# A change to a kernel

A Trainium2 kernel in Tile for eight cores. Each change is traced through the code before it is run; then its result is given, and at the end why.

## The inputs

From the reference program:

~~~python
kernel_name = 'mk_prb_d1_jaxref_r8_367c42'
_drawn_inputs = setup_float32
def setup_float32(seed: int=0):
    np.random.seed(seed)
    _w = jnp.asarray
    def _L0_attn_setup():
        import jax, jax.numpy as jnp
        import numpy as np
        EMBED_DIM = 128
        NUM_HEADS = 16
        D_K = EMBED_DIM // NUM_HEADS
        B, T = (4, 256)
        key = jax.random.key(0)
        k_x, k_wqkv, k_wo = jax.random.split(key, 3)
        x = jax.random.normal(k_x, (B, T, EMBED_DIM), dtype=jnp.float32)
        std = np.sqrt(2.0 / EMBED_DIM).astype(np.float32)
        W_qkv = jax.random.normal(k_wqkv, (EMBED_DIM, 3 * EMBED_DIM), dtype=jnp.float32) * std
        b_qkv = jnp.zeros((3 * EMBED_DIM,), dtype=jnp.float32)
        W_o = jax.random.normal(k_wo, (EMBED_DIM, EMBED_DIM), dtype=jnp.float32) * std
        b_o = jnp.zeros((EMBED_DIM,), dtype=jnp.float32)
        return {'x': x, 'W_qkv': W_qkv, 'b_qkv': b_qkv, 'W_o': W_o, 'b_o': b_o}
    _L0_attn_in = _L0_attn_setup()
    def _L0_ffn_setup():
        import jax, jax.numpy as jnp
        import numpy as np
        B, S, D, F, E, K = (2, 256, 128, 256, 8, 2)
        key = jax.random.key(0)
        ks = jax.random.split(key, 5)
        scale = 0.02
        return {'x': jax.random.normal(ks[0], (B, S, D), dtype=jnp.float32), 'Wg': jax.random.normal(ks[1], (E, D), dtype=jnp.float32) * scale, 'W1': jax.random.normal(ks[2], (E, F, D), dtype=jnp.float32) * scale, 'W2': jax.random.normal(ks[3], (E, F, D), dtype=jnp.float32) * scale, 'W3': jax.random.normal(ks[4], (E, D, F), dtype=jnp.float32) * scale}
    _L0_ffn_in = _L0_ffn_setup()
    _d = {'L0_attn_x': _L0_attn_in['x'], 'L0_attn_W_qkv': _L0_attn_in['W_qkv'], 'L0_attn_b_qkv': _L0_attn_in['b_qkv'], 'L0_attn_W_o': _L0_attn_in['W_o'], 'L0_attn_b_o': _L0_attn_in['b_o'], 'L0_ffn_Wg': _L0_ffn_in['Wg'], 'L0_ffn_W1': _L0_ffn_in['W1'], 'L0_ffn_W2': _L0_ffn_in['W2'], 'L0_ffn_W3': _L0_ffn_in['W3']}
    _x0 = _d['L0_attn_x']
    _d['L0_attn_x'] = jax.random.normal(jax.random.fold_in(jax.random.key(0), 1), (4, 512, 128), dtype=_x0.dtype)
    del _x0
    return _d
def setup_float32(seed=0):
    import zlib
    import numpy as np
    out = dict(_drawn_inputs(seed))
    spreads = {'L0_attn_b_qkv': (0.0, 0.1), 'L0_attn_b_o': (0.0, 0.345)}
    factors = {'L0_ffn_Wg': 8.0, 'L0_ffn_W1': 8.0, 'L0_ffn_W2': 8.0, 'L0_ffn_W3': 8.0}
    for name, (base, spread) in spreads.items():
        noise = np.random.default_rng([zlib.crc32(name.encode()), seed]).standard_normal(out[name].shape)
        drawn = base * np.exp(spread * noise) if base else spread * noise
        out[name] = jnp.asarray(drawn.astype(out[name].dtype))
    for name, factor in factors.items():
        out[name] = (out[name] * factor).astype(out[name].dtype)
    return out
def setup_inputs():
    return {k: jnp.asarray(v).astype(jnp.bfloat16) for k, v in setup_float32(0).items()}
~~~

## The kernel

This version passes the check below. Lines that stand in the diff are not repeated here, as marked.

~~~python
import ml_dtypes
import numpy as np
import concourse.bass as bass
from concourse import mybir
from concourse.kernels.custom_comms.operand import get_peer_info
from concourse.libnrt import ArmIdentity, TRN2_NUM_CORES_PER_NODE
BF = mybir.dt.bfloat16
F32 = mybir.dt.float32
I32 = mybir.dt.int32
ACT = mybir.ActivationFunctionType
ALU = mybir.AluOpType
AX = mybir.AxisListType
ENG = mybir.EngineType
T, D, H, DK, E, F = 512, 128, 16, 8, 8, 256
NEG = -1.0e30
SCALE = float(DK) ** -0.5
SUM_LO, SUM_HI = 1.0e-18, 1.0e18
N_ARMS = 4 * TRN2_NUM_CORES_PER_NODE
def input_shard_spec():
    every = ("core_a", "core_b", "hbm")
    return {
        "L0_attn_x": (("core_a", "core_b"), None, None),
        "L0_ffn_W1": (every, None, None),
        "L0_ffn_W2": (every, None, None),
        "L0_ffn_W3": (every, None, None),
    }
def _chip(arm):
    first = int(arm) // 8 * 8
    cores = [ArmIdentity(k, n=N_ARMS) for k in range(first, first + 8)]
    return [c.pa for c in sorted(cores, key=lambda c: c.logical % 8)]
def _engines(src, dst):
# ... lines 32 to 39 stand in the diff
    keep = (k <= 2 * i + p).astype(np.float32).reshape(128, 128)
    q = np.arange(128)[:, None, None]
    k = np.arange(256)[None, None, :]
    tri = np.where(k > 2 * q + p, NEG, 0.0).astype(np.float32)
    cb = np.concatenate([keep, iota], axis=1)
    return cb, hmx, tri
def kernel(tc, ins, outs):
    nc = tc.nc
    x = ins["L0_attn_x"]
    wqkv, bqkv = ins["L0_attn_W_qkv"], ins["L0_attn_b_qkv"]
    wo, bo = ins["L0_attn_W_o"], ins["L0_attn_b_o"]
    wg, w1, w2, w3 = ins["L0_ffn_Wg"], ins["L0_ffn_W1"], ins["L0_ffn_W2"], ins["L0_ffn_W3"]
    out = outs[0]
    cb_np, hmx_np, tri_np = _constants()
    cb_d = nc.inline_tensor(cb_np.astype(ml_dtypes.bfloat16), name="const_cb")
    hmx_d = nc.inline_tensor(hmx_np.astype(ml_dtypes.bfloat16), name="const_hm")
    tri_d = nc.inline_tensor(tri_np.astype(ml_dtypes.bfloat16), name="const_tri")
    with (
        tc.sbuf_pool(name="sb", bufs=1) as sb,
        tc.psum_pool(name="ps", bufs=2) as ps,
        tc.psum_pool(name="ms", bufs=3) as ms,
        tc.psum_pool(name="ps1", bufs=1) as ps1,
        nc.allow_low_precision(reason="bf16 operands"),
    ):
        order = tc.manual_schedule(engines={ENG.PE, ENG.DVE, ENG.Activation, ENG.Pool})
# ... lines 65 to 71 stand in the diff
        wo_sb = sb.tile([128, D], BF, name="wo_sb")
        bo_sb = sb.tile([1, D], BF, name="bo_sb")
        tri = sb.tile([128, 2, 256], BF, name="tri")
        nc.sync.dma_start(out=x_sb[:, 0:2], in_=x[0, 0:256].rearrange("(j p) d -> p j d", p=128))
        nc.scalar.preload_act_table_set("natural_log_exp_and_others")
        nc.scalar.dma_start(out=wqkv_sb[:], in_=wqkv[:, :])
        nc.sync.dma_start(out=x_sb[:, 2:4], in_=x[0, 256:512].rearrange("(j p) d -> p j d", p=128))
        nc.sync.dma_start(out=hmx[:], in_=hmx_d[:, :, :])
        nc.sync.dma_start(out=wn[:, 0], in_=w1[0].rearrange("(p s) d -> p s d", s=2))
        nc.sync.dma_start(out=wn[:, 1], in_=w2[0].rearrange("(p s) d -> p s d", s=2))
        nc.sync.dma_start(out=wn[:, 2].rearrange("d s f -> d (s f)"), in_=w3[0])
        nc.sync.dma_start(out=cbt[:], in_=cb_d[:, :])
        nc.sync.dma_start(
            out=xq[:].rearrange("q a c d -> q a (c d)"), in_=x[0].rearrange("(a q c) d -> q a (c d)", a=2, c=2)
        )
        nc.sync.dma_start(out=wo_sb[:], in_=wo[:, :])
        nc.sync.dma_start(out=bo_sb[:], in_=bo[:].rearrange("(o d) -> o d", o=1))
        nc.sync.dma_start(out=tri[:], in_=tri_d[:, :, :])
        iota = cbt[:, 128:136]
        keep2 = cbt[:, 0:128].rearrange("k (p i) -> k p i", p=2)
        ident = sb.tile([128, 128], BF, name="ident")
        center = sb.tile([128, 128], BF, name="center")
        nc.vector.memset(ident[:], 0.0)
        nc.gpsimd.affine_select(
            out=ident[:], in_=ident[:], compare_op=ALU.not_equal, fill=1.0, base=0, pattern=[[-1, 128]],
            channel_multiplier=1,
        )
        zero = sb.tile([128, 512], BF, name="zero")
        nc.vector.memset(zero[:], 0.0)
        eps = sb.tile([128, 1], F32, name="eps")
        nc.vector.memset(eps[:], 1e-5)
        ones = sb.tile([128, 128], BF, name="ones")
        nc.vector.memset(ones[:], 1.0)
        pid = nc.vector.partition_id()
        par = nc.vector.snap(pid % 2, min_val=0, max_val=1)
        bqv = sb.tile([128, 2], BF, name="bqv")
        nc.gpsimd.dma_start(out=bqv[:], in_=bqkv.rearrange("(s p) -> p s", s=3)[:, 0::2])
        wg_sb = sb.tile([8, D], BF, name="wg_sb")
        nc.gpsimd.dma_start(out=wg_sb[:], in_=wg[:, :])
        P = sb.tile([128, 4, H, 4, 64], BF, name="P")
        vaug = sb.tile([128, 4, H, DK + 1], BF, name="vaug")
# ... lines 113 to 126 stand in the diff
        nc.gpsimd.memset(P[:, 1, :, 0, :], 0.0)
        bank = ps1.tile([128, 512], F32, name="bank")
        av = bank[:, 0:288].rearrange("p (a h d) -> p a h d", a=2, h=H)
        av0 = nc.tensor.matmul(
            bank[:], lhsT=zero[:, 0:128], rhs=zero[:], start=True, stop=False, skip_group_check=True,
        )
        def after(ins, first):
            tc.add_manual_dep(
                ins.ins, first.ins.name,
                mybir.DependencyInfo(mybir.DependencyClass.NoSync, mybir.DependencyReason.DATA),
                reason="psum group order",
            )
        def accumulate(dst, first, lhsT, rhs):
            m = nc.tensor.matmul(dst, lhsT=lhsT, rhs=rhs, start=False, stop=False, skip_group_check=True)
            after(m, first)
        def spin(n, w=224):
            for _ in range(n):
                accumulate(bank[:, 288 : 288 + w], av0, zero[:, 0:128], zero[:, 0:w])
        spin(7)
        st = sb.tile([128, 4, 6], F32, name="st")
        mv = sb.tile([128, 4, 2], F32, name="mv")
        lnv = sb.tile([128, 4], F32, name="lnv")
        rstd = sb.tile([128, 4], F32, name="rstd")
        rsb = sb.tile([128, 4], BF, name="rsb")
        def stats(a):
            for j in (2 * a, 2 * a + 1):
                nc.vector.bn_stats(st[:, j, :], x_sb[:, j, :])
            for j in (2 * a, 2 * a + 1):
                nc.vector.bn_aggr(mv[:, j, :], st[:, j, :])
        def inverse_std(a):
            two = slice(2 * a, 2 * a + 2)
            nc.scalar.activation(lnv[:, two], mv[:, two, 1], ACT.Ln, bias=eps[:])
            return two
        rT = sb.tile([128, 4, 128], BF, name="rT")
        xro = sb.tile([128, 2, 128], BF, name="xro")
        xoT = sb.tile([128, 2, 128], BF, name="xoT")
        rso = sb.tile([128, 2, 128], BF, name="rso")
        rsk = sb.tile([128, 2, 128], BF, name="rsk")
        wc = sb.tile([128, 384], BF, name="wc")
        wcq = ms.tile([128, 128], F32, name="wcq", tag="ms")
        rtp0 = ms.tile([128, 2, 128], BF, name="rtp0", tag="ms")
        rbp0 = ms.tile([128, 128], F32, name="rbp0", tag="ms")
        wck = ps.tile([128, 256], F32, name="wck", tag="sc")
        k0 = ps.tile([128, 256], F32, name="k0", tag="sc")
        def flip_x(a, dst):
            for f in range(2):
                nc.tensor.transpose(dst[:, f, :], x_sb[:, 2 * a + f, :], ident[:])
        def mine(dst, src):
            nc.vector.tensor_copy(
                dst.rearrange("p (f i) -> p f i", f=2).unsqueeze(3),
# ... lines 177 to 183 stand in the diff
        def bias_q(a):
            dst = qT[:, 128 * a : 128 * a + 128]
# ... lines 186 to 204 stand in the diff
                P[:, j, :, j, :], P[:, j, :, j, :], keep[:].unsqueeze(1).to_broadcast([128, H, 64]), op=ALU.mult
            )
        def attend(a, j):
            for h in range(H):
                accumulate(
                    av[:, a, h, :], av0, P[:, j, h, 2 * a : 2 * a + 2, :].rearrange("p t i -> p (t i)"),
                    vaug[:, j, h, :],
                )
        rs = sb.tile([128, 2, H], F32, name="rs")
        at = sb.tile([128, 2, H, DK], BF, name="at")
        good = sb.tile([128, 2, H], BF, name="good")
        def normalize():
            nc.vector.reciprocal(rs[:], av[:, :, :, DK])
            nc.vector.tensor_tensor(
                at[:], av[:, :, :, 0:DK], rs[:].unsqueeze(3).to_broadcast([128, 2, H, DK]), op=ALU.mult
            )
        atT = sb.tile([128, 2, 128], BF, name="atT")
        xr = sb.tile([128, 2, D], F32, name="xr")
        def turn():
            atp = ms.tile([128, 2, 128], BF, name="atp", tag="ms")
            for a in range(2):
                nc.tensor.transpose(atp[:, a, :], at[:, a, :, :].rearrange("p h d -> p (h d)"), ident[:])
            nc.vector.tensor_copy(atT[:], atp[:])
        def project():
            yo = ms.tile([128, 2, D], F32, name="yo", tag="ms")
            for a in range(2):
                nc.tensor.matmul(yo[:, a, :], lhsT=ones[0:1, :], rhs=bo_sb[:], start=True, stop=False)
                nc.tensor.matmul(yo[:, a, :], lhsT=bv[:], rhs=wo_sb[:], start=False, stop=False)
                nc.tensor.matmul(yo[:, a, :], lhsT=atT[:, a, :], rhs=wo_sb[:], start=False, stop=True)
            nc.vector.tensor_tensor(
                xr[:].unsqueeze(2), yo[:].unsqueeze(2), xq[:, :, bass.ds(par, 1), :], op=ALU.add
            )
        wgT = sb.tile([128, 8], BF, name="wgT")
        wgc = sb.tile([128, 2, 8], BF, name="wgc")
        gate = sb.tile([128, 2, 8], BF, name="gate")
        rsn = sb.tile([128, 2], F32, name="rsn")
        m8 = sb.tile([128, 2, 8], F32, name="m8")
        i8 = sb.tile([128, 2, 8], mybir.dt.uint32, name="i8")
        i8f = sb.tile([128, 2, 2], F32, name="i8f")
        dm = sb.tile([128, 2], F32, name="dm")
        e2 = sb.tile([128, 2], F32, name="e2")
        pr = sb.tile([128, 2, 2], F32, name="pr")
        pick = sb.tile([128, 2, 2, 8], F32, name="pick")
        rslo = sb.tile([128, 4], BF, name="rslo")
        def gating_scores():
            gps = ms.tile([128, 3, 8], F32, name="gps", tag="ms")
            for a in range(2):
                for k in range(2):
                    nc.tensor.matmul(gps[:, a, :], lhsT=xro[:, a, :], rhs=wgc[:, k, :], start=k == 0, stop=k == 1)
                for f in range(2):
                    for k, part in enumerate((rsb, rslo)):
                        nc.tensor.matmul(
                            gps[64 * f : 64 * f + 64, 2, a : a + 1], lhsT=selv[:],
                            rhs=part[:, 2 * a + f : 2 * a + f + 1], start=k == 0, stop=k == 1,
                        )
            return gps
        def gating_steps(gps):
            for a in range(2):
                nc.vector.max(m8[:, a, :], gps[:, a, :])
            nc.vector.tensor_copy(rsn[:], gps[:, 2, 0:2])
            yield
            nc.vector.tensor_tensor(dm[:], m8[:, :, 1], m8[:, :, 0], op=ALU.subtract)
            for a in range(2):
                nc.vector.max_index(i8[:, a, :], m8[:, a, :], gps[:, a, :])
            yield
            nc.vector.tensor_tensor(dm[:], dm[:], rsn[:], op=ALU.mult)
            nc.vector.tensor_copy(i8f[:], i8[:, :, 0:2])
            yield
        def gating_exp():
            nc.scalar.activation(e2[:], dm[:], ACT.Exp)
        def weight_steps():
            nc.vector.tensor_scalar(pr[:, :, 0], e2[:], 1.0, None, op0=ALU.add)
            nc.vector.tensor_tensor(
                pick[:], iota.unsqueeze(1).unsqueeze(1).to_broadcast([128, 2, 2, 8]),
                i8f[:].unsqueeze(3).to_broadcast([128, 2, 2, 8]), op=ALU.is_equal,
            )
            yield
            nc.vector.reciprocal(pr[:, :, 0], pr[:, :, 0])
            yield
            nc.vector.tensor_tensor(pr[:, :, 1], pr[:, :, 0], e2[:], op=ALU.mult)
            yield
            nc.vector.tensor_tensor(pick[:], pick[:], pr[:].unsqueeze(3).to_broadcast([128, 2, 2, 8]), op=ALU.mult)
            yield
            nc.vector.tensor_tensor(gate[:], pick[:, :, 0, :], pick[:, :, 1, :], op=ALU.add)
        xe = sb.tile([128, E, 2, 128], BF, name="xe")
        def gate_x(half):
            gb = ms.tile([128, 4, 2, 128], BF, name="gb", tag="ms")
            for n in range(4):
                for a in range(2):
                    e = 4 * half + n
                    nc.tensor.transpose(gb[:, n, a, :], gate[:, a, e : e + 1].to_broadcast([128, 128]), ident[:])
            nc.vector.tensor_tensor(
                xe[:, 4 * half : 4 * half + 4, :, :], gb[:], xoT[:].unsqueeze(1).to_broadcast([128, 4, 2, 128]),
                op=ALU.mult,
            )
        wt = sb.tile([128, 6, 128], BF, name="wt")
        wall = sb.tile([128, E, 6, 128], BF, name="wall")
        def flip_w(m):
            for s in range(2):
                blk = wn[:, m].rearrange("d s f -> d (s f)")[:, s::2] if m == 2 else wn[:, m, s, :]
                nc.tensor.transpose(wps[:, 2 * m + s, :], blk, ident[:])
        def exp_std(dst, two):
            nc.scalar.activation(dst[:, two], lnv[:, two], ACT.Exp, scale=-0.5)
        stats(0)
        flip_x(0, rtp0)
        spin(1)
        nc.tensor.matmul(wcq[:], lhsT=center[:], rhs=wqkv_sb[:, 0:128], start=True, stop=True)
        nc.tensor.matmul(wck[:], lhsT=center[:], rhs=wqkv_sb[:, 128:384], start=True, stop=True)
# ... lines 313 to 319 stand in the diff
        spin(1)
        rtp1 = ms.tile([128, 2, 128], BF, name="rtp1", tag="ms")
        flip_x(1, rtp1)
        for f in range(2):
            nc.tensor.matmul(
                rbp0[:, 64 * f : 64 * f + 64], lhsT=rsb[:, f : f + 1].to_broadcast([128, 128]), rhs=selv[:],
                start=True, stop=True,
            )
        stats(1)
        nc.scalar.copy(rT[:, 2:4, :], rtp1[:])
# ... lines 330 to 342 stand in the diff
        nc.tensor.matmul(k1[:], lhsT=wc[:, 128:256], rhs=rT[:, 2:4, :], start=True, stop=True)
# ... lines 344 to 388 stand in the diff
            for arm in tc.SwitchCoreId([ENG.Pool], n=N_ARMS):
                rank = arm.logical % 8
# ... lines 391 to 449 stand in the diff
                for s in range(2):
                    nc.tensor.matmul(
                        h1[:, n, s, :], lhsT=wall[:, 4 * quad + n, s, :], rhs=xoT[:, a, :], start=True, stop=True
                    )
            return h1
        def silu(h1, lo, hi):
            sl = sb.tile([128, hi - lo, 2, 128], BF, name="sl", bufs=6)
            nc.scalar.activation(sl[:], h1[:, lo:hi], ACT.Silu)
            return sl
        def second(a, pair):
            h2 = ms.tile([128, 2, 2, 128], F32, name="h2", tag="ms")
            for n in range(2):
                for s in range(2):
                    e = 2 * pair + n
                    nc.tensor.matmul(
                        h2[:, n, s, :], lhsT=wall[:, e, 2 + s, :], rhs=xe[:, e, a, :], start=True, stop=True
                    )
            return h2
        def hidden(sl, h2):
            hid = sb.tile([128, 2, 2, 128], BF, name="hid", bufs=8)
            nc.vector.tensor_tensor(hid[:], sl, h2[:], op=ALU.mult)
            return hid
        def third(a, pair, hid):
            for n in range(2):
                for s in range(2):
                    accumulate(accs[a], starts[a], hid[:, n, s, :], wall[:, 2 * pair + n, 4 + s, :])
        kept = {}
        def keep_second(a, pair):
# ... lines 478 to 543 stand in the diff
            cnt[0:1, 0:1], min_val=0, max_val=4096,
        )
        with tc.If(count < 2 * H * 128):
# ... lines 547 to 568 stand in the diff
                            nc.vector.tensor_copy(sm[:, 0, :], sf[:, 0, :])
                        nc.vector.tensor_tensor(
                            sm[:, a, :].unsqueeze(1), sf[:, a, :].unsqueeze(1),
                            tri[:, bass.ds(par, 1), :], op=ALU.add,
                        )
                        mx = sb.tile([128, 1], F32, name="mx", tag="mx")
                        nc.vector.tensor_reduce(
                            mx[:], sm[:, 0 : a + 1, :].rearrange("q a k -> q (a k)"), axis=AX.X, op=ALU.max
                        )
                        nc.vector.tensor_scalar(mx[:], mx[:], -1.0, None, op0=ALU.mult)
                        pf = sb.tile([128, 512], BF, name="pf", tag="pf")
                        nc.scalar.activation(
                            pf[:, 0 : 256 * (a + 1)],
                            sm[:, 0 : a + 1, :].rearrange("q a k -> q (a k)"), ACT.Exp, bias=mx[:],
                        )
                        pt = ps.tile([128, 4, 128], BF, name="pt", tag="sc")
                        for j in range(n):
                            nc.tensor.transpose(pt[:, j, :], pf[:, 128 * j : 128 * j + 128], ident[:])
                        pts = sb.tile([128, 4, 128], BF, name="pts", tag="pts")
                        nc.vector.tensor_copy(pts[:, 0:n, :], pt[:, 0:n, :])
                        avf = ps.tile([128, DK + 1], F32, name="avf", tag="sc")
# ... lines 590 to 602 stand in the diff
            project()
        o = sb.tile([128, 2, D], BF, name="o")
        for a in range(2):
            nc.vector.tensor_tensor(o[:, a, :], accs[a], xr[:, a, :], op=ALU.add)
        with tc.collective(
            replica_groups=[list(range(8))], shared_outs=[recv[:]], sems=1
        ) as cc:
            (arrived,) = cc.sems
            for arm in tc.SwitchCoreId([ENG.Pool], n=N_ARMS):
                rank = arm.logical % 8
                cores = _chip(arm)
                if rank:
                    peer = get_peer_info(arm.pa, cores[0])
                    for a in range(2):
                        cc.remote_dma(
                            recv[:, rank // 2, a, rank % 2, :], o[:, a, :], remote_sem=arrived,
                            pid=peer.peer_pid, routing_id=peer.peer_routing_id,
                            dma_engine_mask=peer.peer_dma_mask,
                        )
                else:
                    cc.wait_entry_barrier(synchronizes=[recv[:]])
                    cc.wait_inc(arrived, 2 * sum(_engines(c, arm.pa) for c in cores[1:]), acquire=[recv[:]])
        ov = out.rearrange("b (a q p) d -> q b a p d", a=2, p=2)
        nc.sync.dma_start(out=ov[:, 0, :, 0, :], in_=o[:])
        nc.scalar.dma_start(out=ov[:, 0, :, 1, :], in_=recv[:, 0, :, 1, :])
        nc.sync.dma_start(
            out=ov[:, 1:4].rearrange("q b a p d -> q (b a) (p d)"),
            in_=recv[:, 1:4].rearrange("q b a p d -> q (b a) (p d)"),
        )
~~~

## The check

Each version is built for the chip and then run in the instruction-level simulator with its race detector on. The run must end, and the outputs must be finite and agree with the reference within bounds. A version can fail by a data race, a semaphore race, a deadlock, NaN or inf, wrong values, a read of memory that it has not written, or a refusal by the build. The simulator fills memory that was never written with NaN and refuses most reads of bytes that still belong to an earlier tile. Tile gives a tile its slot at its first write; tiles of one tag take their slots in the order in which the code first writes them, while other ready work may be reordered; a deadlock over slots is found when the kernel is built.

## Change 1, to the kernel above

~~~diff
--- before.py
+++ after.py
@@ -32,8 +32,8 @@
     return get_peer_info(src, dst).peer_dma_mask.bit_count()
 def _constants():
     iota = np.tile(np.arange(8, dtype=np.float32), (128, 1))
-    hmx = np.zeros((128, 8, 64), np.float32)
-    hmx[np.arange(128), (np.arange(128) // DK) % 8, :] = 1.0
+    hmx = np.zeros((128, 4, 64), np.float32)
+    hmx[np.arange(128), (np.arange(128) // DK) % 4, :] = 1.0
     k = np.arange(128)[:, None, None]
     p = np.arange(2)[None, :, None]
     i = np.arange(64)[None, None, :]
@@ -65,7 +65,7 @@
         order.__enter__()
         x_sb = sb.tile([128, 4, D], BF, name="x_sb")
         wqkv_sb = sb.tile([128, 384], BF, name="wqkv_sb")
-        hmx = sb.tile([128, 8, 64], BF, name="hmx")
+        hmx = sb.tile([128, 4, 64], BF, name="hmx")
         cbt = sb.tile([128, 136], BF, name="cbt")
         xq = sb.tile([128, 2, 2, D], BF, name="xq")
         wn = sb.tile([128, 3, 2, D], BF, name="wn")
@@ -113,14 +113,12 @@
         recv = sb.tile([128, 4, 2, 2, D], BF, name="recv")
         bq = sb.tile([128, 1], F32, name="bq")
         bv = sb.tile([128, 128], BF, name="bv")
-        KT = [sb.tile([128, 512], BF, name=f"KT{g}") for g in range(2)]
+        KT = sb.tile([128, 512], BF, name="KT")
         selv = sb.tile([128, 64], BF, name="selv")
         nc.vector.tensor_copy(
             selv[:].unsqueeze(2), ident[:].rearrange("p (i c) -> p i c", c=2)[:, :, bass.ds(par, 1)]
         )
         nc.vector.tensor_scalar(center[:], ident[:], -1.0 / D, None, op0=ALU.add)
-        for g in range(2):
-            nc.gpsimd.memset(KT[g][64 - 64 * g : 128 - 64 * g, :], 0.0)
         nc.gpsimd.memset(vaug[:, :, :, DK : DK + 1], 1.0)
         nc.gpsimd.tensor_copy(bq[:], bqv[:, 0:1])
         nc.gpsimd.tensor_copy(bv[:], bqv[:, 1:2].to_broadcast([128, 128]))
@@ -177,7 +175,7 @@
                 src.rearrange("p f (i c) -> p f i c", c=2)[:, :, :, bass.ds(par, 1)],
             )
         qT = sb.tile([128, 256], BF, name="qT")
-        QE = sb.tile([128, 8, 4, 64], BF, name="QE")
+        QE = sb.tile([128, 4, 4, 64], BF, name="QE")
         def scale_q(a, q):
             dst = qT[:, 128 * a : 128 * a + 128]
             nc.vector.tensor_tensor(dst, q[:], rso[:, a, :], op=ALU.mult)
@@ -186,19 +184,21 @@
             nc.vector.tensor_scalar(dst, dst, bq[:], SCALE, op0=ALU.add, op1=ALU.mult)
         def expand_q(t, eng=nc.vector):
             eng.tensor_tensor(
-                QE[:, :, t, :], qT[:, 64 * t : 64 * t + 64].unsqueeze(1).to_broadcast([128, 8, 64]), hmx[:],
+                QE[:, :, t, :], qT[:, 64 * t : 64 * t + 64].unsqueeze(1).to_broadcast([128, 4, 64]), hmx[:],
                 op=ALU.mult,
             )
         keep = sb.tile([128, 64], BF, name="keep")
         def scores(j, t):
             scale = rstd[:, j : j + 1] if j < 2 else 1.0
-            s = ps.tile([128, 2, 8, 64], F32, name="s", tag="sc")
-            for g in range(2):
+            s = ps.tile([128, 4, 4, 64], F32, name="s", tag="sc")
+            for r in range(4):
+                rows = slice(32 * r, 32 * r + 32)
                 nc.tensor.matmul(
-                    s[:, g, :, :], lhsT=KT[g][:, 128 * j : 128 * j + 128], rhs=QE[:, :, t, :], start=True, stop=True
+                    s[:, r, :, :], lhsT=KT[rows, 128 * j : 128 * j + 128], rhs=QE[rows, :, t, :],
+                    start=True, stop=True,
                 )
             nc.scalar.activation(
-                P[:, j, :, t, :], s[:].rearrange("p g h i -> p (g h) i"), ACT.Exp, scale=scale
+                P[:, j, :, t, :], s[:].rearrange("p r h i -> p (r h) i"), ACT.Exp, scale=scale
             )
         def mask(j, eng=nc.vector):
             eng.tensor_tensor(
@@ -313,7 +313,7 @@
         nc.scalar.copy(rT[:, 0:2, :], rtp0[:])
         two = inverse_std(0)
         exp_std(rsb, two)
-        nc.scalar.copy(wc[:, 128:256], wck[:, 0:128])
+        nc.scalar.copy(wc[:, 128:384], wck[:])
         exp_std(rstd, two)
         mine(xro[:, 0, :], rT[:, 0:2, :])
         nc.vector.tensor_copy(wc[:, 0:128], wcq[:])
@@ -330,13 +330,14 @@
         q0 = ms.tile([128, 128], F32, name="q0", tag="ms")
         nc.tensor.matmul(q0[:], lhsT=wc[:, 0:128], rhs=xro[:, 0, :], start=True, stop=True)
         nc.tensor.matmul(k0[:], lhsT=wc[:, 128:256], rhs=rT[:, 0:2, :], start=True, stop=True)
+        wgp = ps.tile([128, 2, 8], F32, name="wgp", tag="sc")
+        nc.tensor.matmul(wgp[:, 0, :], lhsT=wg_sb[:], rhs=ident[0:8, 0:8], start=True, stop=True)
         nc.vector.tensor_copy(rso[:, 0, :], rbp0[:])
-        nc.scalar.copy(KT[0][0:64, 0:256], k0[0:64, :])
+        nc.vector.tensor_copy(wgT[:], wgp[:, 0, :])
         two = inverse_std(1)
-        nc.scalar.copy(KT[1][64:128, 0:256], k0[64:128, :])
+        nc.scalar.copy(KT[:, 0:256], k0[:])
         exp_std(rsb, two)
         exp_std(rstd, two)
-        nc.scalar.copy(wc[:, 256:384], wck[:, 128:256])
         nc.gpsimd.tensor_tensor(rslo[:], rstd[:], rsb[:], op=ALU.subtract)
         nc.gpsimd.memset(recv[:], 0.0)
         k1 = ms.tile([128, 256], F32, name="k1", tag="ms")
@@ -344,45 +345,52 @@
         wps = ms.tile([128, 6, 128], BF, name="wps", tag="ms")
         flip_w(0)
         flip_w(1)
-        spin(1)
+        nc.tensor.matmul(wgp[:, 1, :], lhsT=center[:], rhs=wgT[:], start=True, stop=True)
+        flip_w(2)
+        nc.scalar.copy(wt[:], wps[:])
         rbp1 = ms.tile([128, 2, 128], BF, name="rbp1", tag="ms")
         for f in range(2):
             nc.tensor.transpose(rbp1[:, f, :], rsb[:, 2 + f : 3 + f].to_broadcast([128, 128]), ident[:])
-        flip_w(2)
+        spin(1)
         scale_q(0, q0)
         mine(xro[:, 1, :], rT[:, 2:4, :])
         bias_q(0)
+        nc.vector.tensor_copy(wgc[:, 0, :], wgp[:, 1, :])
         expand_q(0)
         scores(0, 0)
         expand_q(1)
         nc.vector.tensor_copy(rsk[:], rbp1[:])
+        spin(2)
+        nc.vector.tensor_tensor(wgc[:, 1, :], wgp[:, 1, :], wgc[:, 0, :], op=ALU.subtract)
         scores(0, 1)
         q1 = ms.tile([128, 128], F32, name="q1", tag="ms")
         nc.tensor.matmul(q1[:], lhsT=wc[:, 0:128], rhs=xro[:, 1, :], start=True, stop=True)
         mine(rso[:, 1, :], rsk[:])
-        def keep_k(g):
-            rows = slice(64 * g, 64 * g + 64)
-            nc.vector.tensor_tensor(
-                KT[g][rows, 256:512], k1[rows, :], rsk[rows].rearrange("p f k -> p (f k)"), op=ALU.mult
-            )
-        keep_k(0)
+        nc.vector.tensor_tensor(KT[:, 256:512], k1[:], rsk[:].rearrange("p f k -> p (f k)"), op=ALU.mult)
         scale_q(1, q1)
-        keep_k(1)
+        nc.vector.tensor_copy(keep[:].unsqueeze(1), keep2[:, bass.ds(par, 1), :])
         bias_q(1)
+        spin(3)
+        gps = gating_scores()
         spin(4)
-        wgp = ms.tile([128, 8], BF, name="wgp", tag="ms")
-        nc.tensor.transpose(wgp[:], wg_sb[:], ident[0:8, 0:8])
         scores(1, 1)
-        nc.vector.tensor_copy(wgT[:], wgp[:])
         expand_q(2)
-        expand_q(3, nc.gpsimd)
-        nc.vector.tensor_copy(wt[:], wps[:])
+        expand_q(3)
         spin(4)
         vps = ms.tile([128, 4, H, DK], F32, name="vps", tag="ms")
         for j in range(4):
             nc.tensor.matmul(vps[:, j, :, :], lhsT=rT[:, j, :], rhs=wc[:, 256:384], start=True, stop=True)
-        wgf = ms.tile([128, 8], F32, name="wgf", tag="ms")
-        nc.tensor.matmul(wgf[:], lhsT=center[:], rhs=wgT[:], start=True, stop=True)
+        xc = ms.tile([128, 256], F32, name="xc", tag="ms")
+        nc.tensor.matmul(xc[:], lhsT=center[:], rhs=xro[:].rearrange("p a i -> p (a i)"), start=True, stop=True)
+        steps = gating_steps(gps)
+        next(steps)
+        next(steps)
+        next(steps)
+        gating_exp()
+        nc.vector.tensor_tensor(
+            vaug[:, :, :, 0:DK], vps[:], rstd[:].unsqueeze(2).unsqueeze(3).to_broadcast([128, 4, H, DK]), op=ALU.mult
+        )
+        spin(2)
         scores(2, 2)
         with tc.collective(replica_groups=[list(range(8))], shared_outs=[wall[:]], sems=1) as cc:
             (landed,) = cc.sems
@@ -391,59 +399,42 @@
                 cores = _chip(arm)
                 masks = [get_peer_info(arm.pa, c).peer_dma_mask for c in cores]
                 near = min(masks)
-                moves = []
-                for same in sorted(set(masks)):
-                    to = [c for c, m in zip(cores, masks) if m == same]
-                    moves.append((same if same == near else same & ~near, to))
-                cc.remote_dma_fused([
-                    bass.RemoteDMATransfer(
-                        dma_engine_mask=engines, srcs=[wt[:]],
-                        dsts=[
-                            bass.Dst(
-                                wall[:, rank], rid=get_peer_info(arm.pa, c).peer_routing_id,
-                                pnc=get_peer_info(arm.pa, c).peer_pid, write_sem=landed.sem,
-                            ) for c in to
-                        ],
-                    ) for engines, to in moves
-                ])
-                total = sum(e.bit_count() * len(to) for e, to in moves)
+                sides = [
+                    [(near, c) for c, m in zip(cores, masks) if m == near],
+                    [(m & ~near, c) for c, m in zip(cores, masks) if m != near],
+                ]
+                for k in range(4):
+                    moves = []
+                    for engines, c in (side[(k + rank) % 4] for side in sides):
+                        peer = get_peer_info(arm.pa, c)
+                        to = bass.Dst(
+                            wall[:, rank], rid=peer.peer_routing_id, pnc=peer.peer_pid, write_sem=landed.sem
+                        )
+                        moves.append(bass.RemoteDMATransfer(dma_engine_mask=engines, srcs=[wt[:]], dsts=[to]))
+                    cc.remote_dma_fused(moves)
+                total = sum(engines.bit_count() for side in sides for engines, _ in side)
                 cc.wait_inc(landed, total, acquire=[wall[:]])
         nc.gpsimd.memset(P[:, 3, :, 2, :], 0.0)
-        nc.vector.tensor_copy(wgc[:, 0, :], wgf[:])
-        nc.vector.tensor_copy(keep[:].unsqueeze(1), keep2[:, bass.ds(par, 1), :])
-        nc.vector.tensor_tensor(wgc[:, 1, :], wgf[:], wgc[:, 0, :], op=ALU.subtract)
-        nc.vector.tensor_tensor(
-            vaug[:, :, :, 0:DK], vps[:], rstd[:].unsqueeze(2).unsqueeze(3).to_broadcast([128, 4, H, DK]), op=ALU.mult
-        )
-        gps = gating_scores()
-        xc = ms.tile([128, 256], F32, name="xc", tag="ms")
-        nc.tensor.matmul(xc[:], lhsT=center[:], rhs=xro[:].rearrange("p a i -> p (a i)"), start=True, stop=True)
+        mask(0)
+        spin(4)
         scores(3, 3)
-        mask(0)
-        steps = gating_steps(gps)
-        next(steps)
+        steps = weight_steps()
         next(steps)
         nc.vector.tensor_tensor(
             xoT[:].rearrange("p a i -> p (a i)"), xc[:], rso[:].rearrange("p a i -> p (a i)"), op=ALU.mult
         )
-        next(steps)
-        gating_exp()
-        spin(2)
-        scores(0, 2)
+        for _ in steps:
+            pass
         mask(1)
         attend(0, 0)
-        for _ in weight_steps():
-            pass
+        scores(0, 2)
+        gate_x(0)
         scores(1, 2)
+        gate_x(1)
         attend(0, 1)
         scores(0, 3)
-        gate_x(0)
-        scores(1, 3)
-        gate_x(1)
         mask(2)
-        scores(2, 3)
         mask(3)
-        nc.scalar.preload_act_table_set("silu_and_others")
         def first(a, quad):
             h1 = ps.tile([128, 4, 2, 128], F32, name="h1", tag="sc")
             for n in range(4):
@@ -478,66 +469,67 @@
             h2 = second(a, pair)
             kept[a, pair] = sb.tile([128, 2, 2, 128], BF, name=f"h2_{a}{pair}")
             nc.vector.tensor_copy(kept[a, pair][:], h2[:])
-        sl, hid, h2, h1 = {}, {}, {}, {}
+        sl, hid, h1 = {}, {}, {}
+        def hide(a, pair, src=None):
+            src = sl[a, pair // 2][:, 2 * (pair % 2) : 2 * (pair % 2) + 2] if src is None else src
+            hid[a, pair] = hidden(src, kept[a, pair])
         keep_second(0, 0)
+        keep_second(0, 1)
+        scores(1, 3)
+        attend(1, 3)
+        keep_second(0, 2)
+        scores(2, 3)
+        nc.scalar.preload_act_table_set("silu_and_others")
         attend(1, 0)
-        keep_second(0, 1)
-        attend(1, 3)
+        keep_second(0, 3)
         h1[0, 0] = first(0, 0)
-        keep_second(0, 2)
         sl[0, 0] = silu(h1[0, 0], 0, 4)
+        attend(1, 1)
         h1[0, 1] = first(0, 1)
         sl[0, 1] = silu(h1[0, 1], 0, 4)
-        attend(1, 1)
         attend(1, 2)
+        keep_second(1, 0)
         normalize()
         nc.vector.tensor_scalar(good[:], av[:, :, :, DK], SUM_LO, None, op0=ALU.is_ge)
+        keep_second(1, 1)
         nc.vector.scalar_tensor_tensor(good[:], av[:, :, :, DK], SUM_HI, good[:], op0=ALU.is_le, op1=ALU.mult)
         cnt = sb.tile([1, 1], I32, name="cnt")
         cntf = sb.tile([1, 1], F32, name="cntf")
-        keep_second(0, 3)
-        keep_second(1, 0)
         turn()
+        keep_second(1, 2)
+        cps = ms.tile([1, 32], F32, name="cps", tag="ms")
+        nc.tensor.matmul(cps[:], lhsT=ones[:, 0:1], rhs=good[:].rearrange("p a h -> p (a h)"), start=True, stop=True)
+        nc.vector.tensor_reduce(cntf[:], cps[:], axis=AX.X, op=ALU.add)
+        project()
+        nc.vector.tensor_copy(cnt[:], cntf[:])
         h1[1, 0] = first(1, 0)
         sl[1, 0] = silu(h1[1, 0], 0, 4)
-        cps = ms.tile([1, 32], F32, name="cps", tag="ms")
-        nc.tensor.matmul(cps[:], lhsT=ones[:, 0:1], rhs=good[:].rearrange("p a h -> p (a h)"), start=True, stop=True)
-        accs = [bank[:, 0:128], None]
+        hide(0, 0)
+        hide(0, 1)
+        accs = [bank[:, 0:128], ms.tile([128, D], F32, name="acc", tag="ms")[:]]
         starts = [
             nc.tensor.matmul(
-                accs[0], lhsT=zero[:, 0:128], rhs=zero[:, 0:128], start=True, stop=False, skip_group_check=True
-            ),
-            None,
+                accs[a], lhsT=zero[:, 0:128], rhs=zero[:, 0:128], start=True, stop=False, skip_group_check=True
+            )
+            for a in range(2)
         ]
-        hid[0, 0] = hidden(sl[0, 0][:, 0:2], kept[0, 0])
-        hid[0, 1] = hidden(sl[0, 0][:, 2:4], kept[0, 1])
-        nc.vector.tensor_reduce(cntf[:], cps[:], axis=AX.X, op=ALU.add)
+        keep_second(1, 3)
         third(0, 0, hid[0, 0])
         third(0, 1, hid[0, 1])
-        keep_second(1, 1)
         h1[1, 1] = first(1, 1)
-        nc.vector.tensor_copy(cnt[:], cntf[:])
-        hid[0, 2] = hidden(sl[0, 1][:, 0:2], kept[0, 2])
-        hid[0, 3] = hidden(sl[0, 1][:, 2:4], kept[0, 3])
+        hide(0, 2)
+        hide(0, 3)
         sla = silu(h1[1, 1], 0, 2)
         slb = silu(h1[1, 1], 2, 4)
-        project()
         third(0, 2, hid[0, 2])
         third(0, 3, hid[0, 3])
-        acc1 = ms.tile([128, D], F32, name="acc", tag="ms")
-        accs[1] = acc1[:]
-        starts[1] = nc.tensor.matmul(
-            accs[1], lhsT=zero[:, 0:128], rhs=zero[:, 0:128], start=True, stop=False, skip_group_check=True
-        )
-        h2[1, 2] = second(1, 2)
-        h2[1, 3] = second(1, 3)
-        hid[1, 0] = hidden(sl[1, 0][:, 0:2], kept[1, 0])
-        hid[1, 1] = hidden(sl[1, 0][:, 2:4], kept[1, 1])
+        hide(1, 0)
+        hide(1, 1)
         third(1, 0, hid[1, 0])
         third(1, 1, hid[1, 1])
-        hid[1, 2] = hidden(sla[:], h2[1, 2])
+        hide(1, 2, sla[:])
         third(1, 2, hid[1, 2])
-        hid[1, 3] = hidden(slb[:], h2[1, 3])
+        hide(1, 3, slb[:])
         third(1, 3, hid[1, 3])
         order.__exit__(None, None, None)
         count = nc.values_load(
@@ -547,22 +539,21 @@
             rba = ps.tile([128, 2, 128], BF, name="rba", tag="sc")
             for j in range(2):
                 nc.tensor.transpose(rba[:, j, :], rsb[:, j : j + 1].to_broadcast([128, 128]), ident[:])
-            for g in range(2):
-                nc.vector.tensor_tensor(KT[g][:, 0:256], KT[g][:, 0:256], rba[:].rearrange("p j k -> p (j k)"), op=ALU.mult)
-            with tc.For_i(0, 8, 1) as hh:
+            nc.vector.tensor_tensor(KT[:, 0:256], KT[:, 0:256], rba[:].rearrange("p j k -> p (j k)"), op=ALU.mult)
+            with tc.For_i(0, 4, 1) as hh:
                 qs = sb.tile([128, 256], BF, name="qs")
                 nc.vector.tensor_copy(
                     qs[:].unsqueeze(1), QE[:, bass.ds(hh, 1), :, :].rearrange("p h t i -> p h (t i)")
                 )
-                for g in range(2):
-                    rows = slice(64 * g, 64 * g + 64)
+                for g in range(4):
+                    rows = slice(32 * g, 32 * g + 32)
                     for a in range(2):
                         n = 2 * a + 2
                         sf = ps.tile([128, 2, 256], F32, name="sf", tag="sc")
                         nc.tensor.matmul(
                             sf[:, 0 : a + 1].rearrange("q a k -> q (a k)"),
                             lhsT=qs[rows, 128 * a : 128 * a + 128],
-                            rhs=KT[g][rows, 0 : 256 * (a + 1)], start=True, stop=True,
+                            rhs=KT[rows, 0 : 256 * (a + 1)], start=True, stop=True,
                         )
                         sm = sb.tile([128, 2, 256], F32, name="sm", tag="sm")
                         if a:
@@ -590,13 +581,13 @@
                         for j in range(n):
                             nc.tensor.matmul(
                                 avf[:], lhsT=pts[:, j, :],
-                                rhs=vaug[:, j, bass.ds(hh + 8 * g, 1), :].rearrange("p h d -> p (h d)"),
+                                rhs=vaug[:, j, bass.ds(hh + 4 * g, 1), :].rearrange("p h d -> p (h d)"),
                                 start=j == 0, stop=j == n - 1,
                             )
                         rf = sb.tile([128, 1], F32, name="rf", tag="rf")
                         nc.vector.reciprocal(rf[:], avf[:, DK : DK + 1])
                         nc.vector.tensor_scalar(
-                            at[:, a, bass.ds(hh + 8 * g, 1), :].rearrange("p h d -> p (h d)"), avf[:, 0:DK], rf[:],
+                            at[:, a, bass.ds(hh + 4 * g, 1), :].rearrange("p h d -> p (h d)"), avf[:, 0:DK], rf[:],
                             None, op0=ALU.mult,
                         )
             turn()
~~~

### Trace

1. Hunks in order.
 - `hmx` becomes [128,4,64], with its constant `% 4`.
 - `KT` becomes one [128,512] tile; the zero memsets go.
 - `QE` becomes [128,4,4,64]; `expand_q` broadcasts to 4.
 - `scores`: `s` is [128,4,4,64] F32, tag "sc"; four matmuls over `rows = slice(32 * r, 32 * r + 32)`.
 - `wc[:, 128:384]` is copied at once; `wgp` moves to tag "sc" as F32 [128,2,8].
 - `flip_w(2)`, the `wt` copy, `wgc`, `keep`, `gating_scores`, `xc` and `vaug` move earlier; `expand_q(3)` moves to the Vector engine.
 - Collective: four fused sends of two moves each, on the same `landed` semaphore.
 - Expert part reordered; `acc` allocated earlier from "ms"; `hide` added.
 - Fallback: four groups of 32 rows, loop of 4.

2. Head indexing. Partition p belongs to head p // 8. For r=0, p 0..31 are heads 0..3; for r=2, p 64..95 are heads 8..11; for r=3, p 96..127 are heads 12..15. `(p // 8) % 4` gives h within the group, and `"p r h i -> p (r h) i"` gives 4r+h. The fallback uses `hh + 4 * g`. All agree. The zero rows are no longer needed, since each matmul contracts only its own 32 rows. `KT[:, 0:256]` is written by `nc.scalar.copy(KT[:, 0:256], k0[:])` and the rest by the multiplication with `rsk`, before `scores(2, 2)` reads it.

3. Tag "sc", two slots. First writes: `wck`, `k0`, `wgp`, `s`(0,0), `s`(0,1). `wgp` needs `wck` free: its one reader, the copy into `wc[:, 128:384]`, precedes and waits on nothing later. `s`(0,0) takes `k0`'s slot after the `KT` copy. `s`(0,1) takes `wgp`'s slot after `wgc[:, 1, :]` is written, which the Vector stream has before anything that depends on `scores(0, 1)`. No cycle.

4. Tag "ms", three slots. `q0`, `k1`, `wps` may be live when `rbp1` comes. `q0` is freed by `scale_q(0, q0)` and `wps` by the Scalar copy into `wt`; neither needs `rbp1`. `q1` can follow once `q0`, `wps` or `k1` is free; `k1`'s reader needs `rsk`, not `q1`. Then `gps`, `vps`, `xc` are three, with `q1` read before them. `acc` later holds one slot for good, leaving two for the last `h2`, enough because each `keep_second` copies its tile out. No deadlock follows.

5. Gating order. `gating_steps` has three yields, and three `next(steps)` calls run everything through `i8f`. `gating_exp` then reads `dm`. The second `steps = weight_steps()` runs its first piece, then `xoT`, then the rest, so `gate` exists before `gate_x(0)`. `wgT` comes from `wg_sb.T` times an 8x8 identity, exact in fp32. Both halves of `wgc` are written before `gating_scores`.

6. Attention order. `attend(0, 0)` needs P(0,0), P(0,1) and `mask(0)`: all earlier. `attend(1, 3)` needs P(3,3), `mask(3)` and the zero in `P[:, 3, :, 2, :]`: earlier. `attend(1, 1)` needs (1,2) and (1,3); `attend(1, 2)` needs (2,2), (2,3) and `mask(2)`: earlier. The Silu table preload follows the last `scores`.

7. Collective. Each send covers (k+rank)%4 of both sides; over k=0..3 every index 0..3 is used once, so a side of four is covered exactly. The total equals the former sum, near bits for near cores and `m & ~near` for the rest. The sides' lengths rest on `get_peer_info`, whose values are not printed; no fault is shown here. Within one fused call the two masks are disjoint.

8. Accumulators. `accs[0]` reuses `bank[:, 0:128]` with `start=True`. `normalize` and both `good` operations read `av` earlier in the code, so the write waits for them. `acc` has its own start before its first `third`. Closed.

9. PSUM under the new `scores`. One `s` partition is 4*4*64*4 = 4096 bytes, two banks. Each r writes 4*64*4 = 1024 bytes: r=0 bytes 0..1023 and r=1 bytes 1024..2047, both in the first bank; r=2 and r=3 both in the second. Does anything keep r=0 and r=1 apart in time?
 - Operands: `KT[rows, ...]` and `QE[rows, ...]` start at partitions 0, 32, 64, 96, so the matmuls sit in row tiles 0, 32, 64, 96 with all output partitions 0..127.
 - The Trainium skill's tensor engine page says matmuls in distinct row groups run concurrently, their starts about 4 ns apart. With N=256 each streams for roughly 100 ns warm, so r=0 and r=1 overlap almost wholly.
 - The Trainium skill's PSUM page says different row tiles cannot access one PSUM bank at once, that software must synchronise them, and that two such writes into one bank and quadrant raise the collision error at four or more fp32 columns. Here there are 256 columns.

10. What could order them? Both are Tensor engine instructions on one tile, issued back to back from `for r in range(4)`; there is no other instruction between r=0 and r=1. Tile gives two Tensor engine instructions queue order only, which it states is not enough across row tiles. `manual_schedule` keeps issue order, and the `accumulate` dependency is NoSync and is not used here. In the old code both matmuls contracted all 128 rows through zero-padded `KT[g]`, and g=0 and g=1 filled separate 2 KiB banks. Both protections go with the change. The pair is unordered at the first call, `scores(0, 0)`, and again for r=2 and r=3.

11. The fallback's 32-row matmuls. Each `sf` is its own tile, and two live tiles do not share a bank, so that path has no such pair. The `wgp` and `project` matmuls with K=8 or K=1 start at row 0, beside full-height ones that use the same rows, so they are not distinct row tiles.

12. Weighing. Slots, indexing, gating order and semaphore totals close on the printed lines. The row-tile pair in one PSUM bank stays open, occurs on every schedule, and is met at the first `scores`. The forecast is a PSUM bank conflict reported as a data race; the remaining doubt is whether the detector models row tiles.

Verdict before the run: it fails with a data race (chance of passing: 24 in 100).

### Result

The version failed with a data race.

~~~text
concourse.bass_interp.WorkerRaceCondition: Worker process crashed during simulation: 1 (exit code 1), 2 (exit code 1), 3 (exit code 1), 4 (exit code 1), 5 (exit code 1), 6 (exit code 1), 7 (exit code 1), 8 (exit code 1)
Worker 1 raised bass_rust.PsumBankConflict: PSUM bank conflict (core 0): PE WRITE(s_269) and the earlier PE WRITE(s_269) both use PSUM bank 2, partitions 0-31, and nothing orders them: the earlier instruction is PE instruction #66 and engine PE is only synchronized with PE instructions through #54. PSUM collision: two Tensor Engine matmuls from different row tiles (stationary operands at SBUF partitions 0 and 32, tiling mode 32x128) write the same PSUM bank quadrant (partitions 0-127 and 0-127) without ordering. The PE array runs different row tiles of one tiling mode concurrently; on trn2 thi [cut]
Prior Instruction I-270 :  PE Matmult wait:S[DVE_88]>=23 out=[dt.float32@s_269_set:[[1024, 128], [1, 256]]] in=[dt.bfloat16@QE_187_set:[[1024, 32], [256, 4], [1, 64]], dt.bfloat16@KT_153_set:[[512, 32], [1, 128]]] start_tensor_calc=True stop_tensor_calc=True tile_size=(32, 128) tile_position=(0, 0) ldweights=False  layer=timed_kernel
Current Instruction I-271 :  PE Matmult out=[dt.float32@s_269_set+256:[[1024, 128], [1, 256]]] in=[dt.bfloat16@QE_187_set+32768:[[1024, 32], [256, 4], [1, 64]], dt.bfloat16@KT_153_set+16384:[[512, 32], [1, 128]]] start_tensor_calc=True stop_tensor_calc=True tile_size=(32, 128) tile_position=(32, 0) ldweights=False  layer=timed_kernel
Prior Instruction Traceback:
File "kernel.py", line 360, in kernel
scores(0, 0)
File "kernel.py", line 196, in scores
nc.tensor.matmul(
~~~

## Trying a fix

Steps 9 and 10 found this: I-270 and I-271 are r=0 and r=1 of `scores(0, 0)`, at row tiles 0 and 32, in PSUM bank 2. Each concurrent row tile that writes the same partitions, as all four here do, needs its own bank; two two-bank tiles of tag "sc" supply four without extra PSUM.

~~~diff
--- before.py
+++ after.py
@@ -191,14 +191,16 @@
         def scores(j, t):
             scale = rstd[:, j : j + 1] if j < 2 else 1.0
-            s = ps.tile([128, 4, 4, 64], F32, name="s", tag="sc")
-            for r in range(4):
-                rows = slice(32 * r, 32 * r + 32)
-                nc.tensor.matmul(
-                    s[:, r, :, :], lhsT=KT[rows, 128 * j : 128 * j + 128], rhs=QE[rows, :, t, :],
-                    start=True, stop=True,
+            for c in range(2):
+                s = ps.tile([128, 2, 8, 64], F32, name="s", tag="sc")
+                for r in range(2):
+                    rows = slice(64 * c + 32 * r, 64 * c + 32 * r + 32)
+                    nc.tensor.matmul(
+                        s[:, r, 0:4, :], lhsT=KT[rows, 128 * j : 128 * j + 128], rhs=QE[rows, :, t, :],
+                        start=True, stop=True,
+                    )
+                nc.scalar.activation(
+                    P[:, j, 8 * c : 8 * c + 8, t, :].rearrange("p (r h) i -> p r h i", r=2),
+                    s[:, :, 0:4, :], ACT.Exp, scale=scale,
                 )
-            nc.scalar.activation(
-                P[:, j, :, t, :], s[:].rearrange("p r h i -> p (r h) i"), ACT.Exp, scale=scale
-            )
         def mask(j, eng=nc.vector):
             eng.tensor_tensor(
~~~

The step between r values is 2048 bytes, so each row tile has its own bank, and a slot is reused only after its Exp read. Head order stays 8c+4r+h. Slots remain 4096 bytes. `wgp` may now hold the slot the second `s` wants, but its readers need no score. The pattern with three free dimensions and a fault hidden in the split sends or the reordered expert part are the remaining risks. Chance of passing: 77 in 100.

The patched version passed the check.

The run confirms that the patch cures the fault in the simulator; the patched version was not run on a chip. All four 32-row tiles stay, but each `scores` call now takes two "sc" tiles and issues two Exp activations. The two slots of the tag now hold the tiles of one call where they held those of two, so where two calls follow each other the second call's first matmuls wait for the first Exp of the call before, but not for its second. Half of each bank of `s` stays unused. The printed code shows no other place to mend.

## Why change 1 failed

The deciding rule is in the message and in the Trainium skill's PSUM page: different row tiles may not access one bank at the same time, and queue order does not prevent it. Before the change each matmul of `scores` contracted all 128 rows, and each filled a bank of its own.

A chip would be harmed too: the same page reports error 1004 for such pairs at four or more fp32 columns.

The trace in hindsight. Steps 9 and 10 decided it.

Step 7 rested on mask values that are not printed, and on side lengths of four. The patched version keeps that collective and the "ms" order of step 4, so the check settles those doubts for the simulator. The "sc" order of step 3 now has two `s` tiles per call, and it built and ran without a deadlock. The doubt in step 12, whether the detector models row tiles, is settled: it does.

To carry over. When a change splits a matmul's contraction into several row tiles, compute the bytes each tile writes and check that no two unsynchronised row tiles write the same 2 KiB bank in the same 32-partition quadrant.
